# A change to a kernel

A Trainium2 kernel in Tile. Each change is traced through the code before it is run; then its result is given, and at the end why.

## The inputs

The reference program's inputs, by name, type and shape:

~~~text
x: float32 [4, 512, 256]
ctx_1024: float32 [4, 1024, 256]
mask_1x1xSxS2_ik0: int32 [1, 1, 512, 1024]
L0_attn_w_qkv: float32 [256, 3072]
L0_attn_w_o: float32 [1024, 256]
L0_attn_log_p: float32 [16, 1, 1]
L0_attn_log_a: float32 [16, 1, 1]
L0_attn_w1: float32 [32, 32]
L0_attn_b1: float32 [32]
L0_attn_w2: float32 [32, 16]
L0_attn_b2: float32 [16]
L0_xattn_Wq: float32 [256, 256]
L0_xattn_Wk: float32 [256, 256]
L0_xattn_Wv: float32 [256, 256]
L0_xattn_Wo: float32 [256, 256]
L0_xattn_bo: float32 [256]
L0_ffn_Wq: float32 [256, 512]
L0_ffn_Wk: float32 [256, 512]
L0_ffn_Ws: float32 [256, 40]
L0_ffn_Wd: float32 [256, 40]
L0_ffn_Wv: float32 [5, 256, 64]
L0_ffn_Wo: float32 [5, 64, 256]
L1_attn_W_qkv: float32 [768, 256]
L1_attn_W_o: float32 [256, 256]
L1_xattn_w_q: float32 [256, 256]
L1_xattn_b_q: float32 [256]
L1_xattn_w_k: float32 [256, 256]
L1_xattn_b_k: float32 [256]
L1_xattn_w_v: float32 [256, 256]
L1_xattn_b_v: float32 [256]
L1_xattn_w_o: float32 [256, 256]
L1_xattn_b_o: float32 [256]
L1_ffn_gate_w: float32 [32, 256]
L1_ffn_gate_bias: float32 [32]
L1_ffn_w_gate: float32 [32, 128, 256]
L1_ffn_w_up: float32 [32, 128, 256]
L1_ffn_w_down: float32 [32, 256, 128]
L1_ffn_sh_gate: float32 [256, 256]
L1_ffn_sh_up: float32 [256, 256]
L1_ffn_sh_down: float32 [256, 256]
~~~

## The kernel

This version passes the check below. Parts that the changes do not touch are left out, as marked.

~~~python
from contextlib import ExitStack
import numpy as np
import concourse.bass as bass
import concourse.tile as tile
from concourse import mybir
from concourse.masks import make_identity
F32 = mybir.dt.float32
BF16 = mybir.dt.bfloat16
I32 = mybir.dt.int32
AF = mybir.ActivationFunctionType
ALU = mybir.AluOpType
AX = mybir.AxisListType
PSUM = bass.MemoryType.PSUM
P = 128
B, S, D = 4, 512, 256
NT = B * S // P
TB = S // P
SC = 1024
H = 16
FH, FE, FD = 8, 5, 64
E, NX = 32, 34
EPS = 1e-5
BIG = -float(2 ** 30)
NEG = -1e30
class Ctx:
    pass
def t_(pool, shape, dtype, tag, bufs=None):
    return pool.tile(list(shape), dtype, name=tag, tag=tag, bufs=bufs)
def moments(k, work, b):
    nc = k.nc
    mv = t_(work, [P, TB, 2], F32, "ln_mv", 2)
    rstd = t_(work, [P, TB], F32, "ln_rstd", 2)
    def tile_(i):
        st = t_(work, [P, 6], F32, "ln_st", 2)
        nc.vector.bn_stats(out=st, in_=k.x[:, b * TB + i, :])
        nc.vector.bn_aggr(out=mv[:, i, :], in_=st)
    def root():
        nc.vector.tensor_scalar(rstd, mv[:, :, 1], EPS, None, ALU.add)
        nc.gpsimd.tensor_tensor(rstd, rstd, k.mhalf[:, 0:TB], ALU.pow)
    return mv, rstd, [lambda i=i: tile_(i) for i in range(TB)] + [root]
def normed(k, work, b, mv, rstd):
    xn = t_(work, [P, TB, D], F32, "ln_xn", 1)
    for i in range(TB):
        k.nc.vector.tensor_scalar(
            xn[:, i], k.x[:, b * TB + i, :], mv[:, i, 0:1], rstd[:, i : i + 1],
            ALU.subtract, ALU.mult,
        )
    return xn
def transposed(k, xn, xnT, i):
    tp = k.ps()
    for c in range(2):
        k.nc.tensor.transpose(tp[:, c * P : (c + 1) * P], xn[:, i, c * P : (c + 1) * P], k.ident)
    k.nc.scalar.copy(
        xnT[:, :, i * P : (i + 1) * P], tp[:, 0:256].rearrange("p (c t) -> p c t", c=2)
    )
def layernorm_T(k, work, b, xnT):
    mv, rstd, units = moments(k, work, b)
    for u in units:
        u()
    xn = normed(k, work, b, mv, rstd)
    for i in range(TB):
        transposed(k, xn, xnT, i)
def proj(k, out, lhsT, rhs, start=True, stop=True):
    for c in range(2):
        k.nc.tensor.matmul(
            out, lhsT=lhsT(c), rhs=rhs(c), start=start and c == 0, stop=stop and c == 1
        )
def add_to_x(k, tok, y):
    k.nc.vector.tensor_tensor(k.x[:, tok, :], k.x[:, tok, :], y, ALU.add)
def l0_attn(k, a):
    nc = k.nc
    with ExitStack() as ctx:
        wp = ctx.enter_context(k.tc.tile_pool(name="a0_w", bufs=1))
        work = ctx.enter_context(k.tc.tile_pool(name="a0_work", bufs=1))
        dp = ctx.enter_context(k.tc.tile_pool(name="a0_dram", bufs=1, space=bass.MemoryType.DRAM))
        hpp = ctx.enter_context(k.tc.tile_pool(name="a0_hp", bufs=1, space=PSUM))
        ring = ctx.enter_context(k.tc.tile_pool(name="a0_ring", bufs=6, space=PSUM))
# ... lines 78 to 107 left out
        xnTs, scr, sts, shifts, hds = {}, {}, {}, {}, {}
        def norm(b):
            xnTs[b] = t_(work, [P, 2, S], F32, "xnT", 1)
            layernorm_T(k, work, b, xnTs[b])
        def turned(b, side, g):
            w = t_(work, [P, 2, 2, P], F32, "wqk", 3)
            nc.sync.dma_start(out=w, in_=a["l0a_wqk"][:, side, g])
            xnT = xnTs[b]
            tc_ = t_(work, [P, 2, S], F32, "rope_c", 1)
            ts_ = t_(work, [P, 2, S], F32, "rope_s", 1)
            for half in range(2):
                ps = k.ps()
                proj(k, ps, lambda c: w[:, half, c, :], lambda c: xnT[:, c, :])
                nc.vector.tensor_tensor(tc_[:, half], ps, cs[:, 0, :], ALU.mult)
                nc.vector.tensor_tensor(ts_[:, half], ps, cs[:, 1, :], ALU.mult)
            nc.gpsimd.tensor_tensor(qk[:, side, 0, g, :], tc_[:, 0], ts_[:, 1], ALU.subtract)
            nc.gpsimd.tensor_tensor(qk[:, side, 1, g, :], tc_[:, 1], ts_[:, 0], ALU.add)
        def values(b, i, n):
            ps = k.ps()
            proj(
                k, ps, lambda c: xnTs[b][:, c, i * P : (i + 1) * P],
                lambda c: wv[:, c, n * 512 : (n + 1) * 512],
            )
            nc.scalar.copy(v[:, i, n * 512 : (n + 1) * 512], ps)
# ... lines 132 to 157 left out
        def fetch(b, ib):
            n = (ib + 1) * P
            of = scr.pop((b, ib)).rearrange("(q g i) h j -> q (i h) g j", q=4, g=4)
            sts[b, ib] = []
            for q in range(4):
                st = t_(work, [P, 4, S - P + P * (ib % 2)], F32, f"st{ib % 2}", 4)
                nc.sync.dma_start(out=st[:, :, :n], in_=of[q])
                sts[b, ib].append(st)
        def hidden(b, ib, g):
            n = ib * P + 8 * g + 8
            s = sts[b, ib][g // 4][:, g % 4, :]
            hp = t_(hpp, [P, 2, 512], F32, "hp")
            for half in range(2):
                rows = slice(half * 64, half * 64 + 64)
                nc.tensor.matmul(hp[:, half, :n], lhsT=w1s[rows], rhs=s[rows, :n], start=True, stop=True)
            hd = hds[b, ib, g] = t_(work, [P, 2, S], F32, "hd", 2)
            nc.vector.tensor_tensor(hd[:, :, :n], hp[:, :, :n], hk[:, :, S - n :], ALU.add)
            nc.scalar.activation(hd[:, :, :n], hd[:, :, :n], AF.Gelu)
            nc.gpsimd.tensor_tensor(s[:, :n], s[:, :n], kerm[:, S - n :], ALU.add)
# ... lines 177 to 192 left out
        def softmax(b, ib, half):
            shift = shifts.pop((b, ib, half))
            den = t_(work, [P, 8], F32, "den", 2)
            for j in range(8):
                g = half * 8 + j
                n = ib * P + 8 * g + 8
                s = sts[b, ib][g // 4][:, g % 4, :]
                nc.scalar.activation(
                    s[:, :n], s[:, :n], AF.Exp, bias=shift[:, j : j + 1], accum_out=den[:, j : j + 1]
                )
                if g < 15:
                    nc.gpsimd.memset(s[:, n : (ib + 1) * P], 0.0)
            nc.vector.reciprocal(den, den)
            for j in range(8):
                g = half * 8 + j
                n = ib * P + 8 * g + 8
                s = sts[b, ib][g // 4][:, g % 4, :]
                nc.gpsimd.tensor_scalar(s[:, :n], s[:, :n], den[:, j : j + 1], None, ALU.mult)
# ... lines 211 to 236 left out
                        lhsT=v[:, jb, h * 64 : h * 64 + 64], rhs=pj[:, h, :], start=True, stop=True,
                    )
            if jb == 0:
                nc.scalar.copy(oT, op)
            else:
                nc.vector.tensor_tensor(oT, op, oT, ALU.add)
        def rows(b, ib):
            oT = oTs.pop((b, ib))
            sts.pop((b, ib))
            y = k.ps()
            for c in range(8):
                nc.tensor.matmul(
                    y[:, :D], lhsT=oT[:, c, :], rhs=wo[:, c, :], start=c == 0, stop=c == 7
                )
            add_to_x(k, b * TB + ib, y[:, :D])
        def begin_list(b):
            out = [(1.5, lambda: norm(b))]
            return out + [(3.6, lambda s=s, g=g: turned(b, s, g)) for g in range(4) for s in range(2)]
        def value_list(b):
            return [(1.8, lambda i=i, n=n: values(b, i, n)) for i in range(TB) for n in range(2)]
        def score_list(b, ib):
            ng = (4, 2, 1, 1)[ib]
            return [
                (0.45 * (ib + 1) * ng, lambda g=g: scores(b, ib, g, ng)) for g in range(0, 4, ng)
            ]
        def output_list(b, ib, hf):
            out = []
            for jb in range(ib + 1):
                out += [(1.5, lambda jb=jb: turn(b, ib, hf, jb)), (1.5, lambda jb=jb: output(b, ib, hf, jb))]
            for i in range(1, len(out) - 1, 2):
                out[i], out[i + 1] = out[i + 1], out[i]
            if hf:
                out.append((3.5, lambda: rows(b, ib)))
            return out
        with k.tc.manual_schedule(
            engines={mybir.EngineType.PE, mybir.EngineType.Activation}
        ):
            for _, f in begin_list(0) + score_list(0, 0) + score_list(0, 1) + value_list(0):
                f()
            fetch(0, 0)
            first, free, last = [], [], None
            for t, (b, ib) in enumerate(blocks):
                if t + 2 < len(blocks):
                    nb, ni = blocks[t + 2]
                    if ni == 0:
                        free += begin_list(nb)
                    free += score_list(nb, ni)
                fetched = t + 1 == len(blocks)
                gap = 2.6 + 8 * (0.35 + 0.13 * (ib + 1))
                before, due = None, 0.0
                for g in range(16):
                    hidden(b, ib, g)
                    if g == 1 and last:
                        softmax(*last, 1)
                    if g == 9:
                        softmax(b, ib, 0)
                    if g == 4 and last:
                        first += output_list(*last, 1)
                        if ib == 0:
                            first += value_list(b)
                    if g == 5:
                        before = len(first)
                    if g == 13:
                        first += output_list(b, ib, 0)
                    rest = sum(x for x, _ in first + free)
                    if g < 4 and last:
                        rest += 3.0 * blocks[t - 1][1] + 6.5 + 14.0 * (ib == 0)
                    if g < 13:
                        rest += 3.0 * (ib + 1)
                    share = max(1.0, (rest - 14.0 - (0, 2, 1)[(g < 4) + (g < 12)] * 7.0) / (16 - g))
                    due = min(due, 0.0) + (share + 6.0 if g in (3, 11) else share)
                    while due > 0.0 and (free or first):
                        x, f = first.pop(0) if first else free.pop(0)
                        if before:
                            before -= 1
                        f()
                        due -= x
                    if g == 12:
                        while before:
                            first.pop(0)[1]()
                            before -= 1
                    if before == 0 and not fetched:
                        fetch(*blocks[t + 1])
                        fetched = True
                    if g:
                        refined(b, ib, g - 1)
                refined(b, ib, 15)
                last = (b, ib)
            softmax(*last, 1)
            for _, f in first + free + output_list(*last, 1):
                f()
NORM = 2 * TB + 2
class Part:
    def __init__(self, prep, nk, y_rows, causal=False, masked=None):
        self.prep, self.nk, self.y_rows, self.causal, self.masked = prep, nk, y_rows, causal, masked
def heads16(k, work, parts, first, more=()):
    nc = k.nc
    ng = 4 * len(parts)
    part = lambda g: parts[min(g, ng - 1) // 4]
    size = lambda g: part(g).nk // P
    plain = not any(p.causal or p.masked for p in parts)
    late = 1 if plain else 2
    start = [0]
    for g in range(ng):
        start.append(start[-1] + size(g))
    seq = [(g, s) for g in range(ng) for s in range(size(g))]
    total = len(seq)
    slots, pos, ptr = [], {}, 0
    for t in range(total):
        lead = size(seq[min(t + 3, total - 1)][0]) + 2
        while ptr < min(t + lead, total):
            slots.append((None, ptr))
            ptr += 1
        pos[t] = len(slots)
        slots.append((t, ptr if ptr < total else None))
        ptr += ptr < total
    at_first = {u: i for i, (_, u) in enumerate(slots) if u is not None}
    def slot(t):
        return pos[0] + t if t < 0 else pos[t] if t < total else pos[total - 1] + t - total + 1
    batch, mx, q2s, pts, avs, uns, ons, oTs = {}, {}, {}, {}, {}, {}, {}, {}
    def on_pe(g, h):
        return part(g).masked is not None and h >= 2
    def step(t, u, heads):
        pa, pb = {}, {}
        if t:
            g, kb = t
            this = part(g)
            kT, c = batch[g // 4][1], g % 4
            q0 = kb * P if this.causal else 0
            w = S - q0
            if t not in pts:
                pts[t] = t_(work, [P, 4, 512], F32, "pT", 3)
            pT = pts[t]
        if u:
            ug, s = u
            other = part(ug)
            nh = other.nk // 512
            uqT, ukT = batch[ug // 4][:2]
            uc = ug % 4
            qb, kh = ((1, 0, 3, 2)[s], 0) if other.causal else divmod(s, nh)
            uw = (qb + 1) * P if other.causal else 512
            if ug not in mx:
                mx[ug] = t_(work, [P, TB, nh, 4], F32, f"mx{nh}", 3)
        for h in heads:
            if t:
                pa[h] = k.ps()
            if u:
                pb[(h + 2) % 4] = k.ps()
        for h in heads:
            if t:
                rows = slice(h * 32, h * 32 + 32)
                nc.tensor.matmul(
                    pa[h][:, :w], lhsT=kT[rows, c, kb * P : (kb + 1) * P], rhs=q2s[g][rows, q0:],
                    start=True, stop=not on_pe(g, h), tile_position=(h * 32, 0),
                )
            if u:
                r = (h + 2) % 4
                rows = slice(r * 32, r * 32 + 32)
                nc.tensor.matmul(
                    pb[r][:, :uw], lhsT=uqT[rows, uc, qb * P : (qb + 1) * P],
                    rhs=ukT[rows, uc, kh * 512 : kh * 512 + uw],
                    start=True, stop=True, tile_position=(r * 32, 0),
                )
        for h in pa:
            if on_pe(g, h):
                nc.tensor.matmul(
                    pa[h], lhsT=k.identb, rhs=this.masked["mask_kT"][:, kb, :], start=False,
                    stop=True,
                )
        for h in pa:
            nc.scalar.activation(pT[:, h, :w], pa[h][:, :w], AF.Exp)
        if t and this.causal:
            block = pT[:, heads[0] : heads[-1] + 1, 0:P]
            nc.gpsimd.affine_select(
                out=block, in_=block, compare_op=ALU.is_ge, fill=0.0, base=0,
                pattern=[[0, len(heads)], [1, P]], channel_multiplier=-1,
            )
        if t and this.masked and heads[-1] == 3:
            nc.vector.tensor_tensor(
                pT[:, 0:2], pT[:, 0:2],
                this.masked["keep_kT"][:, kb, :].unsqueeze(1).to_broadcast([P, 2, 512]), ALU.min,
            )
        for r in pb:
# ... lines 420 to 428 left out
            nc.vector.tensor_tensor_reduce(
                out=junk[:, :uw], in0=pb[r][:, :uw], in1=mask,
                scale=1.0, scalar=-3.0e38, op0=ALU.add, op1=ALU.max, accum_out=to,
            )
    def lowest(g):
        m = mx.pop(g)
        if part(g).nk > 512:
            m2 = t_(work, [P, TB, 4], F32, "m2", 2)
            nc.vector.tensor_tensor(m2, m[:, :, 0, :], m[:, :, 1, :], ALU.max)
        else:
            m2 = m[:, :, 0, :]
        nc.vector.tensor_scalar(k.m4[g % 2][:, :, :, 16], m2, -1.0, None, ALU.mult)
    def fold(g):
        tp = k.ps()
        for qb in range(TB):
            nc.tensor.transpose(
                tp[:, qb * P : (qb + 1) * P], k.m4[g % 2][:, qb].rearrange("p h e -> p (h e)"),
                k.ident,
            )
        q2s[g] = t_(work, [P, S], F32, "q2", 2)
        nc.vector.tensor_tensor(q2s[g], tp, batch[g // 4][0][:, g % 4, :], ALU.add)
    def output(g, kb):
        v, c = batch[g // 4][2], g % 4
        nkb = size(g)
        q0 = kb * P if part(g).causal else 0
        pT = pts.pop((g, kb))
        if kb == 0:
            avs[g] = t_(k.avp, [P, 512], F32, "av")
        for h in range(4):
            nc.tensor.matmul(
                avs[g][h * 32 : h * 32 + 32, q0:],
                lhsT=v[:, kb, (c * 4 + h) * 32 : (c * 4 + h) * 32 + 32],
                rhs=pT[:, h, : S - q0], start=kb == 0, stop=kb == nkb - 1,
                tile_position=(0, h * 32),
            )
        if kb == nkb - 1:
            uns[g] = t_(work, [P, 512], F32, "un", 1)
            nc.scalar.copy(uns[g], avs.pop(g))
    def divide(g):
        un = uns.pop(g)
        tp = k.ps()
        for qb in range(TB):
            nc.tensor.transpose(tp[:, qb * P : (qb + 1) * P], un[:, qb * P : (qb + 1) * P], k.ident)
        tp = tp.rearrange("p (q h e) -> p q h e", q=TB, h=4)
        rec = t_(work, [P, TB, 4, 1], F32, "rec", 2)
        nc.vector.reciprocal(rec, tp[:, :, :, 16:17])
        if g % 2 == 0:
            ons[g // 2] = t_(work, [P, TB, 8, 16], F32, "on", 1)
        nc.vector.tensor_tensor(
            ons[g // 2][:, :, g % 2 * 4 : g % 2 * 4 + 4, :], tp[:, :, :, 0:16],
            rec.to_broadcast([P, TB, 4, 16]), ALU.mult,
        )
    def turn(g):
        b, c = g // 4, g % 4 // 2
        on = ons.pop(g // 2)
        tp = k.ps()
        for qb in range(TB):
            nc.tensor.transpose(
                tp[:, qb * P : (qb + 1) * P], on[:, qb].rearrange("p h e -> p (h e)"), k.ident
            )
        if c == 0:
            oTs[b] = t_(work, [P, 2, S], F32, "oT", 1)
        nc.scalar.copy(oTs[b][:, c, :], tp)
    def rows(j, i):
        parts[j].y_rows(i, oTs[j][:, :, i * P : (i + 1) * P])
    todo = {}
    def at(i, f, *x):
        todo.setdefault(i, []).append((f, x))
    def begin(j):
        qT, kT, v, units = parts[j].prep()
        batch[j] = qT, kT, v
        return units
    ET = mybir.EngineType
    with k.tc.manual_schedule(engines={ET.PE, ET.DVE, ET.Pool, ET.SP}):
        units = begin(0)
        for u in units[:first]:
            u()
        units = units[first:]
        for i, u in enumerate(units):
            at(i * (pos[0] - 2) // len(units), u)
        for g in range(ng):
            end = slot(start[g + 1] + late)
            at(slot(start[g] - 3), lowest, g)
            at(slot(start[g] - 2), fold, g)
            at(end, divide, g)
            if g % 2:
                at(end + 1, turn, g)
            if g % 4 == 3:
                for i in range(TB):
                    at(end + 2 + i // (1 if size(g) > 4 else 2), rows, g // 4, i)
        for j in range(1, len(parts)):
            i0 = at_first[start[4 * j - 4]] + 1
            i1 = slot(start[4 * j - 4]) + 1
            i2 = at_first[start[4 * j]] - (4 if parts[j].causal else 2)
            def divide_up(j=j, i0=i0, i1=i1, i2=i2):
                units = begin(j)
                for i, u in enumerate(units[:NORM]):
                    at(i0 + i * (i1 - i0) // NORM, u)
                for i, u in enumerate(units[NORM:]):
                    at(i1 + i * (i2 - i1) // (len(units) - NORM), u)
            at(i0 - 1, divide_up)
        for i, u in enumerate(more):
            at(pos[0] + 2 + i * (total - size(0)) // len(more), u)
        for i in range(len(slots) + late + 6):
            t, u = slots[i] if i < len(slots) else (None, None)
            this = seq[t] if t is not None else None
            ahead = seq[u] if u is not None else None
            both = this and ahead
            if this or ahead:
                step(this, ahead, (0, 1) if both else (0, 1, 2, 3))
            done = t - late if t is not None else i - len(slots) + total - late
            if (t is not None or i >= len(slots)) and 0 <= done < total:
                output(*seq[done])
            if both:
                step(this, ahead, (2, 3))
            for f, x in todo.pop(i, ()):
                f(*x)
def pools16(k, ctx, name):
    wp = ctx.enter_context(k.tc.tile_pool(name=name + "_w", bufs=1))
    work = ctx.enter_context(k.tc.tile_pool(name=name + "_work", bufs=1))
    ring = ctx.enter_context(k.tc.tile_pool(name=name + "_ring", bufs=7, space=PSUM))
    k.avp = ctx.enter_context(k.tc.tile_pool(name=name + "_av", bufs=1, space=PSUM))
    k.ps = lambda: t_(ring, [P, 512], F32, "ps")
    return wp, work
def padded(k, wp, nk, a):
    nc = k.nc
    k.m4, bufs = [], []
    for i in range(2):
        k.m4.append(t_(wp, [P, TB, 4, 32], F32, f"m4_{i}"))
        bufs.append((
            t_(wp, [P, 4, S], F32, f"qT{i}"), t_(wp, [P, 4, nk], F32, f"kT{i}"),
            t_(wp, [P, nk // P, 512], F32, f"v{i}"),
        ))
    def preset(i, lo=0, hi=nk):
        qT, kT, v = bufs[i]
        ve = v[:, lo // P : hi // P].rearrange("p b (h e) -> p (b h) e", e=32)
        if i == lo == 0:
            for m4 in k.m4:
                nc.gpsimd.memset(m4, 0.0)
        nc.gpsimd.memset(kT[:, :, lo:hi], 0.0)
        for h in range(4):
            r = h * 32 + 16
            nc.sync.dma_start(out=kT[r : r + 1, :, lo:hi], in_=a["ones"][:, :, lo:hi])
        if lo == 0:
            nc.gpsimd.memset(qT, 0.0)
        nc.gpsimd.memset(ve[:, :, 17:32], 0.0)
        nc.gpsimd.memset(ve[:, :, 16:17], 1.0)
    return bufs, preset
def spread(k, to, of, rows=((0, 0, 16),), eng=None):
    to = to.rearrange("p (c j) n -> p j c n", j=2)
    for h in range(8):
        for a, b, n in rows:
            r = h % 4 * 32 + a
            (eng or k.nc.sync).dma_start(
                out=to[r : r + n, h // 4], in_=of[h * 16 + b : h * 16 + b + n]
            )
def pools(k, ctx, name):
    wp = ctx.enter_context(k.tc.tile_pool(name=name + "_w", bufs=1))
    work = ctx.enter_context(k.tc.tile_pool(name=name + "_work", bufs=1))
    k.big = ctx.enter_context(k.tc.tile_pool(name=name + "_big", bufs=2, space=PSUM))
    k.small = ctx.enter_context(k.tc.tile_pool(name=name + "_small", bufs=2, space=PSUM))
    k.ps = lambda: t_(k.small, [P, 512], F32, "small")
    return wp, work
def load(k, wp, a, name, dtype=F32, eng=None, tag=None):
    w = t_(wp, a[name].shape, dtype, tag or name)
    (eng or k.nc.sync).dma_start(out=w, in_=a[name])
    return w
def l0_xattn(k, a):
    with ExitStack() as ctx:
        wp, work = pools16(k, ctx, "l0x")
        bufs, preset = padded(k, wp, SC, a)
        k.masked, more = masks(k, work, a)
        parts = cross(k, a, "l0x_", wp, work, bufs, preset)
        heads16(k, work, parts, 23, more=more)
def l1_heads(k, a):
    with ExitStack() as ctx:
        wp, work = pools16(k, ctx, "l1")
        bufs, preset = padded(k, wp, SC, a)
        parts = causal(k, a, wp, work, bufs, preset)
        parts += cross(k, a, "l1x_", wp, work, bufs, None, k.masked)
        heads16(k, work, parts, 19)
def cross(k, a, pre, wp, work, bufs, preset, masked=None):
    nc = k.nc
    if True:
        rest = {}
        def fetch(*names):
            for n in names:
                if n == "keep_kT":
                    of = t_(wp, [P, 2560], F32, "held").bitcast(BF16)[:, : SC // P * S]
                    rest[n] = of.rearrange("p (b q) -> p b q", b=SC // P)
                else:
                    rest[n] = t_(wp, masked[n].shape, masked[n].dtype, n)
                nc.sync.dma_start(out=rest[n], in_=masked[n])
        def later():
            for n in ("wk", "wq", "bqk", "wo", "bo", "wv") + ("bv",) * (masked is not None):
                rest[n] = load(k, wp, a, pre + n, tag="l1_wv" if masked and n == "wv" else None)
            if masked:
                fetch("scale", "mask_q")
            else:
                rest["scale"] = t_(wp, [P, S], F32, "scale")
                nc.gpsimd.memset(rest["scale"], 0.25)
        def bias():
            wo = rest["wo"]
            bvb = t_(work, [P, 2, P], F32, "un", 1)
            nc.vector.tensor_copy(bvb, rest["bv"].unsqueeze(2).to_broadcast([P, 2, P]))
            ps = k.ps()
            proj(k, ps[:, :D], lambda c: bvb[:, c, :], lambda c: wo[:, c, :])
            nc.vector.tensor_tensor(rest["bo"], ps[:, :D], rest["bo"], ALU.add)
        def prep(b):
            cT = t_(work, [P, 2, SC], F32, "cT", 1)
            nc.sync.dma_start(out=cT, in_=a["ctxT"][:, b])
            if b == 0:
                later()
            xnT = t_(work, [P, 2, S], F32, "xnT", 1)
            qT, kT, v = bufs[b % 2]
            xs = {}
            mv, rstd, stats = moments(k, work, b)
            def norm():
                if b == 0 and masked:
                    bias()
                xs[0] = normed(k, work, b, mv, rstd)
                xb = k.x[:, b * TB : (b + 1) * TB, :]
                nc.gpsimd.tensor_tensor(xb, xb, rest["bo"].unsqueeze(1).to_broadcast([P, TB, D]), ALU.add)
            def keys(c, n):
                if n == c == 0:
                    xs["k"] = t_(work, [P, 2, SC], F32, "stage", 1)
                cols = slice(n * 256, (n + 1) * 256)
                ps = k.ps()
                proj(
                    k, ps[:, :256], lambda i: rest["wk"][:, i, c * P : (c + 1) * P],
                    lambda i: cT[:, i, cols],
                )
                nc.scalar.activation(
                    xs["k"][:, c, cols], ps[:, :256], AF.Identity, bias=rest["bqk"][:, 2 + c : 3 + c]
                )
                if c and n == SC // 256 - 1:
                    spread(k, kT, xs["k"])
            def values(kb):
                ps = k.ps()
                proj(
                    k, ps[:, :D], lambda i: cT[:, i, kb * P : (kb + 1) * P], lambda i: rest["wv"][:, i, :]
                )
                nc.scalar.copy(
                    v[:, kb, :].rearrange("p (h e) -> p h e", e=32)[:, :, 0:16],
                    ps[:, :D].rearrange("p (h e) -> p h e", e=16),
                )
            def queries(c, n):
                if n == c == 0:
                    xs["q"] = t_(work, [P, 2, S], F32, "stage", 1)
                cols = slice(n * 256, (n + 1) * 256)
                ps = k.ps()
                proj(
                    k, ps[:, :256], lambda i: rest["wq"][:, i, c * P : (c + 1) * P],
                    lambda i: xnT[:, i, cols],
                )
                nc.vector.scalar_tensor_tensor(
                    xs["q"][:, c, cols], ps[:, :256], rest["bqk"][:, c : c + 1], rest["scale"][:, cols],
                    ALU.add, ALU.mult,
                )
                if c and n:
                    spread(k, qT, xs["q"])
                    if masked and b == 0:
                        fetch("mask_kT", "keep_kT")
            turns = [norm] + [lambda i=i: transposed(k, xs[0], xnT, i) for i in range(TB)]
            presets = [lambda: preset(b)] * (b < 2 and preset is not None)
            ks = [lambda c=c, n=n: keys(c, n) for c in range(2) for n in range(SC // 256)]
            if b or masked:
                units = stats + turns + presets + ks
            else:
                units = stats + presets + ks + turns
            units += [lambda c=c, n=n: queries(c, n) for c in range(2) for n in range(2)]
            units += [lambda kb=kb: values(kb) for kb in range(SC // P)]
            return qT, kT, v, units
        def y_rows(b, i, oT):
            y = k.ps()
            proj(k, y[:, :D], lambda c: oT[:, c, :], lambda c: rest["wo"][:, c, :])
            add_to_x(k, b * TB + i, y[:, :D])
        return [
            Part(
                lambda b=b: prep(b), SC, lambda i, oT, b=b: y_rows(b, i, oT),
                masked=rest if masked else None,
            )
            for b in range(B)
        ]
def masks(k, work, a):
    nc = k.nc
    mask_q = t_(k.dp, [P, TB, SC], BF16, "mask_q")
    mask_kT = t_(k.dp, [P, SC // P, S], BF16, "mask_kT")
    keep_kT = t_(k.dp, [P, SC // P, S], BF16, "keep_kT")
    scale = t_(k.dp, [P, S], F32, "scale")
    zero_kT = t_(work, [P, SC // P, S], BF16, "zero_kT", 1)
    big = t_(work, [P, 1, S], BF16, "big", 1)
    held = {}
    def load_(name, i):
        held["mi", i] = t_(work, [P, SC], I32, "mi", 2)
        of = a[name][:, i, :] if name == "mask_q" else a[name][:, 2 * i : 2 * i + 2, :]
        nc.sync.dma_start(out=held["mi", i], in_=of)
    def zeros_q(i):
        m = held["m", i] = t_(work, [P, SC], BF16, "mb", 3)
        nc.gpsimd.tensor_scalar(m, held["mi", i], 0.0, None, ALU.is_equal)
    def none(i):
        n = held["n", i] = t_(work, [P, 1], F32, "none", 2)
        nc.vector.tensor_reduce(n, held["m", i], AX.X, ALU.min)
        nc.vector.tensor_scalar(n, n, -BIG, BIG, ALU.mult, ALU.add)
    def big_q(i):
        nc.gpsimd.tensor_scalar(held["m", i], held["m", i], held["n", i], None, ALU.mult)
    def store_q(i):
        nc.sync.dma_start(out=mask_q[:, i, :], in_=held["m", i])
    def zeros_k(i):
        nc.gpsimd.tensor_scalar(
            zero_kT[:, 2 * i : 2 * i + 2, :].rearrange("p a b -> p (a b)"), held["mi", i], 0.0,
            None, ALU.is_equal,
        )
    def scales():
        ones = t_(work, [P, P], BF16, "ones", 1)
        nc.vector.memset(ones, 1.0)
        ps = k.ps()
        for i in range(SC // P):
            nc.tensor.matmul(
                ps, lhsT=ones, rhs=zero_kT[:, i, :], start=i == 0, stop=i == SC // P - 1
            )
        sc = held["sc"] = t_(work, [P, S], F32, "sc", 1)
        nc.vector.tensor_scalar(sc, ps, SC - 0.5, 0.25, ALU.is_lt, ALU.mult)
        nc.vector.tensor_scalar(big[:, 0, :], sc, 4.0 * BIG, None, ALU.mult)
    def big_k(i):
        m, u = held["m", i], held["u", i] = [t_(work, [P, 2, S], BF16, "mb", 3) for _ in range(2)]
        nc.gpsimd.tensor_tensor(
            m, zero_kT[:, 2 * i : 2 * i + 2, :], big.to_broadcast([P, 2, S]), ALU.mult
        )
        nc.gpsimd.tensor_scalar(u, m, -0.5, 3.0e38, ALU.is_ge, ALU.mult)
    def store_k(i):
        nc.sync.dma_start(out=mask_kT[:, 2 * i : 2 * i + 2, :], in_=held["m", i])
        nc.sync.dma_start(out=keep_kT[:, 2 * i : 2 * i + 2, :], in_=held["u", i])
    units = []
    for i in range(TB):
        units += [lambda i=i: load_("mask_q", i), lambda i=i: zeros_q(i), lambda i=i: none(i)]
        units += [lambda i=i: big_q(i), lambda i=i: store_q(i)]
    for i in range(TB):
        units += [lambda i=i: load_("mask_kT", i), lambda i=i: zeros_k(i)]
    units += [scales, lambda: nc.sync.dma_start(out=scale, in_=held["sc"])]
    for i in range(TB):
        units += [lambda i=i: big_k(i), lambda i=i: store_k(i)]
    return dict(scale=scale, mask_q=mask_q, mask_kT=mask_kT, keep_kT=keep_kT), units
def causal(k, a, wp, work, bufs, preset):
    nc = k.nc
    if True:
        wv = load(k, wp, a, "l1a_wv", tag="l1_wv")
        wo = load(k, wp, a, "l1a_wo")
        both = t_(wp, [P, 2560], F32, "held")
        wqk = both[:, :1024].rearrange("p (i s n) -> p i s n", i=2, s=2)
        tab = both[:, 1024:].rearrange("p (i n) -> p i n", i=3)
        nc.sync.dma_start(out=wqk, in_=a["l1a_wqk"])
        nc.sync.dma_start(out=tab, in_=a["l1a_tab"])
        def prep(b):
            xnT = t_(work, [P, 2, S], F32, "xnT", 1)
            qT, kT, v = bufs[b % 2]
            xs = {}
            mv, rstd, stats = moments(k, work, b)
            def norm():
                xs[0] = normed(k, work, b, mv, rstd)
            def turned(side, half):
                if half == 0:
                    xs["s", side] = t_(work, [P, 2, 2, S], F32, ("stage", "cT")[side], 1)
                st = xs["s", side]
                ps = k.ps()
                proj(
                    k, ps, lambda i: wqk[:, i, side, half * P : (half + 1) * P],
                    lambda i: xnT[:, i, :],
                )
                for own, n in (0, 0), (1, 1 + half):
                    nc.vector.scalar_tensor_tensor(
                        st[:, own, half ^ own], ps, (0.25, 1.0)[side], tab[:, n], ALU.mult, ALU.mult
                    )
            def store(side):
                st = xs["s", side]
                way = xs["w", side] = t_(k.dp, [4, 2, 8, 4, S], F32, "way", 4)
                for half in range(2):
                    nc.gpsimd.tensor_tensor(st[:, 0, half], st[:, 0, half], st[:, 1, half], ALU.add)
                    nc.sync.dma_start(
                        out=way[:, half].rearrange("j i g n -> j (i g) n"), in_=st[:, 0, half]
                    )
            def fetch(side):
                for j in range(4):
                    nc.sync.dma_start(
                        out=(qT, kT)[side][j * 32 : j * 32 + 16, :, 0:S],
                        in_=xs["w", side][j].rearrange("h i g n -> (h i) g n"),
                    )
            def values(i):
                ps = k.ps()
                proj(
                    k, ps[:, :D], lambda c: xnT[:, c, i * P : (i + 1) * P], lambda c: wv[:, c, :]
                )
                nc.scalar.copy(
                    v[:, i, :].rearrange("p (h e) -> p h e", e=32)[:, :, 0:16],
                    ps[:, :D].rearrange("p (h e) -> p h e", e=16),
                )
            units = stats + [norm]
            units += [lambda: preset(b, 0, S)] * (b < 2)
            units += [lambda i=i: transposed(k, xs[0], xnT, i) for i in range(TB)]
            for side in range(2):
                units += [lambda s=side, c=c: turned(s, c) for c in range(2)]
                units += [lambda s=side: store(s)]
            units += [lambda s=side: fetch(s) for side in range(2)]
            units += [lambda i=i: values(i) for i in range(TB)]
            units += [lambda: preset(b, S, SC)] * (b < 2)
            return qT, kT, v, units
        def y_rows(b, i, oT):
            y = k.ps()
            proj(k, y[:, :D], lambda c: oT[:, c, :], lambda c: wo[:, c, :])
            add_to_x(k, b * TB + i, y[:, :D])
        return [
            Part(lambda b=b: prep(b), S, lambda i, oT, b=b: y_rows(b, i, oT), causal=True)
            for b in range(B)
        ]
def top2(k, work, g):
    nc = k.nc
    n = g.shape[1]
    shape = [P, n, FE, FE]
    this, other = g.unsqueeze(3).to_broadcast(shape), g.unsqueeze(2).to_broadcast(shape)
    beats = t_(work, shape, F32, "beats", 2)
    nc.vector.tensor_tensor(beats, other, this, ALU.is_gt)
    ties = t_(work, shape, F32, "ties", 2)
    nc.vector.tensor_tensor(ties, other, this, ALU.is_equal)
    before = k.before5.rearrange("p (a b) -> p a b", a=FE).unsqueeze(1).to_broadcast(shape)
    nc.gpsimd.tensor_tensor(ties, ties, before, ALU.mult)
    nc.gpsimd.tensor_tensor(beats, beats, ties, ALU.add)
    m = t_(work, [P, n, FE], F32, "top2", 2)
    nc.vector.tensor_reduce(m, beats, AX.X, ALU.add)
    nc.vector.tensor_scalar(m, m, 1.5, None, ALU.is_lt)
    return m
def l0_ffn(k, a):
    nc = k.nc
    with ExitStack() as ctx:
        wp, work = pools16(k, ctx, "l0f")
        wqk, wg, wo = (load(k, wp, a, "l0f_" + n) for n in ("wqk", "wg", "wo"))
        k.before5 = load(k, wp, a, "before5")
        batch, prs, dens, pts, avs, uns, os_, zs, zts = ({} for _ in range(9))
        def prep(b):
            xnT = t_(work, [P, 2, S], F32, "xnT", 2)
            qT = t_(work, [P, 4, S], F32, "qT", 2)
            kT = t_(work, [P, 4, S], F32, "kT", 2)
            v = t_(work, [P, TB, FH * FD], F32, "v", 2)
            lg = t_(work, [P, TB * 16, FE], F32, "lg", 2)
            xv = t_(work, [P, TB, FE * FD], F32, "xv", 1)
            sg = t_(work, [P, TB, FH, FE], F32, "sg", 1)
            sel = t_(work, [P, TB * 16, FE], F32, "sel", 2)
            batch[b] = qT, kT, v, sel
            def gates(i):
                ps = k.ps()
                proj(
                    k, ps[:, :400], lambda c: xnT[:, c, i * P : (i + 1) * P], lambda c: wg[:, c, :]
                )
                nc.scalar.copy(
                    lg[:, i * 16 : (i + 1) * 16, :], ps[:, :80].rearrange("p (h e) -> p h e", e=FE)
                )
                nc.scalar.copy(xv[:, i, :], ps[:, 80:400])
            def select():
                nc.scalar.activation(
                    sg.rearrange("p i h e -> p i (h e)"),
                    lg.rearrange("p (i h) e -> p i (h e)", i=TB)[:, :, :40], AF.Sigmoid,
                )
                nc.gpsimd.tensor_copy(sel, top2(k, work, lg))
                nc.gpsimd.tensor_tensor(
                    sg.rearrange("p i h e -> p i (h e)"), sg.rearrange("p i h e -> p i (h e)"),
                    sel.rearrange("p (i h) e -> p i (h e)", i=TB)[:, :, :40], ALU.mult,
                )
            def values(i):
                t = t_(work, [P, FE, FH, FD], F32, "mix", 3)
                for e in range(FE):
                    nc.gpsimd.tensor_tensor(
                        t[:, e],
                        xv[:, i, e * FD : (e + 1) * FD].unsqueeze(1).to_broadcast([P, FH, FD]),
                        sg[:, i, :, e : e + 1].to_broadcast([P, FH, FD]), ALU.mult,
                    )
                nc.gpsimd.tensor_tensor(t[:, 0:2], t[:, 0:2], t[:, 2:4], ALU.add)
                nc.vector.tensor_tensor(t[:, 0], t[:, 0], t[:, 1], ALU.add)
                nc.vector.tensor_tensor(
                    v[:, i, :].rearrange("p (h d) -> p h d", h=FH), t[:, 0], t[:, 4], ALU.add
                )
            def gate():
                for i in range(TB):
                    gates(i)
                select()
                for i in range(TB):
                    values(i)
            def heads(c, side):
                ps = k.ps()
                proj(k, ps, lambda i: wqk[:, i, side, c * P : (c + 1) * P], lambda i: xnT[:, i, :])
                if side == 0:
                    nc.scalar.mul(qT[:, c, :], ps, 0.125)
                else:
                    nc.vector.tensor_copy(kT[:, c, :], ps)
            units = [lambda: layernorm_T(k, work, b, xnT), gate]
            return units + [lambda c=c, s=s: heads(c, s) for c in range(4) for s in range(2)]
        def scores(t, c):
# ... lines 924 to 957 left out
        def output(t, c):
# ... lines 959 to 971 left out
            if c == 3:
                uns[t] = t_(work, [P, 512], F32, "un", 2)
                nc.scalar.copy(uns[t], avs.pop(t))
        def divide(t):
            b, i = divmod(t, TB)
            m = batch[b][3][:, i * 16 + FH : i * 16 + 16, :]
            un = uns.pop(t)
            tp = k.ps()
            for c in range(4):
                nc.tensor.transpose(tp[:, c * P : (c + 1) * P], un[:, c * P : (c + 1) * P], k.ident)
            rec = t_(work, [P, FH, 1], F32, "rec", 2)
            nc.vector.reciprocal(rec[:, :, 0], dens.pop(t))
# ... lines 984 to 998 left out
        def experts(t):
            z = zs.pop(t)
            tp = k.ps()
            for c in range(3):
                n = min(P, FE * FD - c * P)
                nc.tensor.transpose(tp[:n, c * P : (c + 1) * P], z[:, c * P : c * P + n], k.ident)
            zT = zts[t] = t_(work, [P, 3, P], F32, "zT", 2)
            nc.scalar.copy(zT[:, 0:2, :], tp[:, :256].rearrange("p (c t) -> p c t", c=2))
            nc.scalar.copy(zT[:64, 2, :], tp[:64, 256:384])
        def rows(t):
            zT = zts.pop(t)
            y = k.ps()
            for c in range(3):
                n = min(P, FE * FD - c * P)
                nc.tensor.matmul(
                    y[:, :D], lhsT=zT[:n, c, :], rhs=wo[:n, c, :], start=c == 0, stop=c == 2
                )
            add_to_x(k, t, y[:, :D])
        todo = {}
        def at(s, f, *x):
            todo.setdefault(s, []).append((f, x))
# ... lines 1020 to 1028 left out
                def spread(b=b):
                    for i, f in enumerate(prep(b)):
                        at((b - 1) * 16 + 6 + i, f)
# ... lines 1032 to 1044 left out
def l1_ffn(k, a, out):
    nc = k.nc
    ET = mybir.EngineType
    with ExitStack() as ctx:
        wp, work = pools(k, ctx, "l1f")
        accp = ctx.enter_context(k.tc.tile_pool(name="l1f_acc", bufs=1, space=PSUM))
        dp = ctx.enter_context(k.tc.tile_pool(name="l1f_dram", bufs=1, space=bass.MemoryType.DRAM))
        comb = t_(dp, [B, E, S], F32, "comb")
        w = {}
        def fetch(e):
            w[e] = t_(wp, [P, 768], F32, f"w{e}")
            nc.sync.dma_start(out=w[e], in_=a["l1f_w"][e])
        experts = list(range(E, NX)) + list(range(E))
        slots = [(b, e) for b in range(B) for e in experts]
        xnTs, accs, gus, cbs, yTs = {}, {}, {}, {}, {}
        def norm_units(b):
            xnT = xnTs[b] = t_(work, [P, 2, S], F32, "xnT", 2)
            mv, rstd, units = moments(k, work, b)
            xs = {}
            def norm():
                xs[0] = normed(k, work, b, mv, rstd)
            units.append(norm)
            return units + [lambda i=i: transposed(k, xs[0], xnT, i) for i in range(TB)]
        def spread(s):
            b, e = slots[s]
            if e < E:
                cb = cbs[s] = t_(work, [P, S], F32, "cb", 4)
                nc.sync.dma_start(out=cb, in_=comb[b, e : e + 1, :].to_broadcast([P, S]))
        def gate_up(s):
            b, e = slots[s]
            ps = t_(k.big, [P, 2, 512], F32, "big")
            for n in range(2):
                proj(
                    k, ps[:, n, :], lambda c: w[e][:, n * 256 + c * P : n * 256 + c * P + P],
                    lambda c: xnTs[b][:, c, :],
                )
            si = t_(work, [P, 512], F32, "silu", 2)
            nc.scalar.activation(si, ps[:, 0, :], AF.Silu)
            g = gus[s] = t_(work, [P, 512], F32, "gu", 3)
            nc.vector.tensor_tensor(g, ps[:, 1, :], si, ALU.mult)
        def weigh(s):
            if s in cbs:
                nc.gpsimd.tensor_tensor(gus[s], gus[s], cbs.pop(s), ALU.mult)
# ... lines 1088 to 1101 left out
        def y_rows(b, i):
            tp = k.ps()
            for n in range(2):
                nc.tensor.transpose(
                    tp[:, n * P : (n + 1) * P], yTs[b][:, n, i * P : (i + 1) * P], k.ident
                )
            add_to_x(k, b * TB + i, tp[:, :D])
            if i % 2:
                rows = slice(b * TB + i - 1, b * TB + i + 1)
                nc.sync.dma_start(out=out[:, rows], in_=k.x[:, rows])
# ... lines 1112 to 1149 left out
def router(k, work, b, xnT, gw, gb, before8, comb):
    nc = k.nc
    G = 8
    held = {}
    def tile_(name, shape):
        held[name] = t_(work, shape, F32, "r_" + name, 1)
        return held[name]
    def scores():
        ps = k.ps()
        for t in range(TB):
            proj(
                k, ps[:, t * E : (t + 1) * E], lambda c: xnT[:, c, t * P : (t + 1) * P],
                lambda c: gw[:, c, :],
            )
        sc = tile_("sc", [P, TB, E])
        nc.scalar.activation(sc.rearrange("p t e -> p (t e)"), ps[:, : TB * E], AF.Sigmoid)
    def biased():
        sb = tile_("sb", [P, TB, E])
        nc.vector.tensor_tensor(sb, held["sc"], gb.unsqueeze(1).to_broadcast([P, TB, E]), ALU.add)
        held["s4"] = sb.rearrange("p t (g x) -> p (t g) x", x=4)
    def halves():
        s4 = held["s4"]
        nc.vector.tensor_tensor(tile_("hi", [P, TB * G, 2]), s4[:, :, 0:2], s4[:, :, 2:4], ALU.max)
        nc.vector.tensor_tensor(tile_("lo", [P, TB * G, 2]), s4[:, :, 0:2], s4[:, :, 2:4], ALU.min)
    def first():
        hi = held["hi"]
        nc.vector.tensor_tensor(tile_("first", [P, TB * G]), hi[:, :, 0], hi[:, :, 1], ALU.max)
        nc.vector.tensor_tensor(tile_("second", [P, TB * G]), hi[:, :, 0], hi[:, :, 1], ALU.min)
    def second():
        lo, sec = held["lo"], held["second"]
        l1 = tile_("l1", [P, TB * G])
        nc.vector.tensor_tensor(l1, lo[:, :, 0], lo[:, :, 1], ALU.max)
        nc.vector.tensor_tensor(sec, sec, l1, ALU.max)
    def groups():
        gs = tile_("gs", [P, TB, G])
        nc.vector.tensor_tensor(
            gs.rearrange("p t g -> p (t g)"), held["first"], held["second"], ALU.add
        )
    shape = [P, TB, G, G]
    def sides():
        gs = held["gs"]
        return gs.unsqueeze(2).to_broadcast(shape), gs.unsqueeze(3).to_broadcast(shape)
    def beats():
        nc.vector.tensor_tensor(tile_("beats", shape), *sides(), ALU.is_gt)
    def ties():
        nc.vector.tensor_tensor(tile_("ties", shape), *sides(), ALU.is_equal)
    def ties_before():
        before = before8.rearrange("p (a b) -> p a b", a=G).unsqueeze(1).to_broadcast(shape)
        nc.vector.tensor_tensor(held["ties"], held["ties"], before, ALU.mult)
    def beaten():
        nc.vector.tensor_tensor(held["beats"], held["beats"], held["ties"], ALU.add)
    def taken():
        gm = tile_("gm", [P, TB * G, 1])
        nc.vector.tensor_reduce(
            gm[:, :, 0], held["beats"].rearrange("p t a b -> p (t a) b"), AX.X, ALU.add
        )
        nc.vector.tensor_scalar(gm, gm, 3.5, None, ALU.is_lt)
    def masked():
        s4 = held["s4"]
        nc.vector.tensor_tensor(s4, s4, held["gm"].to_broadcast([P, TB * G, 4]), ALU.mult)
    def eight(t):
        if t == 0:
            tile_("rest", [P, TB, E])
        m8 = t_(work, [P, 8], F32, "r_m8", 2)
        nc.vector.max(m8, held["sb"][:, t, :])
        nc.vector.match_replace(
            out=held["rest"][:, t, :], in_to_replace=m8, in_values=held["sb"][:, t, :],
            imm_value=NEG,
        )
    def chosen():
        nc.vector.tensor_tensor(held["rest"], held["rest"], held["sb"], ALU.not_equal)
        nc.vector.tensor_tensor(held["rest"], held["rest"], held["sc"], ALU.mult)
    def total():
        tot = tile_("tot", [P, TB, 1])
        nc.vector.tensor_reduce(tot[:, :, 0], held["rest"], AX.X, ALU.add)
        nc.vector.tensor_scalar(tot, tot, 1e-20, None, ALU.add)
        nc.vector.reciprocal(tot, tot)
    def shares():
        rest = held["rest"]
        nc.vector.tensor_tensor(rest, rest, held["tot"].to_broadcast([P, TB, E]), ALU.mult)
        nc.vector.tensor_scalar(rest, rest, 2.5, None, ALU.mult)
    def turned():
        tp = k.ps()
        for i in range(TB):
            nc.tensor.transpose(tp[:E, i * P : (i + 1) * P], held["rest"][:, i, :], k.ident)
        cT = tile_("cT", [E, S])
        nc.scalar.copy(cT, tp[:E, :])
        nc.sync.dma_start(out=comb[b], in_=cT)
# ... lines 1238 to 1241 left out
def middle(k, a):
    with k.tc.tile_pool(name="masks", bufs=1, space=bass.MemoryType.DRAM) as k.dp:
        l0_xattn(k, a)
        l0_ffn(k, a)
        l1_heads(k, a)
LAYERS = [l0_attn, middle]
def body(tc, a, out, upto=99):
# ... lines 1249 to 1251 left out
    with ExitStack() as ctx:
        const = ctx.enter_context(tc.tile_pool(name="const", bufs=1))
# ... lines 1254 to 1276 left out
def block_diag(w, n):
    r, c = w.shape
    out = np.zeros((n * r, n * c), w.dtype)
    for i in range(n):
        out[i * r : i * r + r, i * c : i * c + c] = w
    return out
def chunks(w):
    return w.reshape(-1, P, w.shape[-1]).transpose(1, 0, 2)
def lay_out(i):
# ... lines 1286 to 1294 left out
    a["l0a_cs"] = np.stack([np.tile(np.cos(ang).T, (4, 1)), np.tile(np.sin(ang).T, (4, 1))], 1)
# ... lines 1296 to 1299 left out
    a["l0a_b1"] = np.tile(i["L0_attn_b1"], 4)[:, None]
    a["l0a_pab"] = np.stack(
        [np.tile(i[n].reshape(-1), 8) for n in ("L0_attn_log_p", "L0_attn_log_a", "L0_attn_b2")], 1
# ... lines 1303 to 1314 left out
    for pre, (name, bq, bk, bo) in pads.items():
# ... lines 1316 to 1318 left out
        a[pre + "bo"] = np.tile(bo[None], (P, 1))
# ... lines 1320 to 1332 left out
    tab = np.tile(np.repeat(np.stack([cos, sin, -sin], 1), 4, 0), (4, 1, 1))
# ... lines 1334 to 1341 left out
    a["before5"] = np.tile(np.tril(np.ones((FE, FE), f), -1).reshape(1, -1), (P, 1))
    a["l1f_gw"] = chunks(i["L1_ffn_gate_w"].T)
    a["l1f_gb"] = np.tile(i["L1_ffn_gate_bias"][None], (P, 1))
    a["l1f_before8"] = np.tile(np.tril(np.ones((8, 8), f), -1).reshape(1, -1), (P, 1))
# ... lines 1346 to 1354 left out
def build(nc, arrays, upto=99):
    a = {
        n: nc.dram_tensor(f"in_{n}", v.shape, mybir.dt.from_np(v.dtype), kind="ExternalInput").ap()
        for n, v in arrays.items()
    }
    out = nc.dram_tensor("out_0", (P, NT, D), F32, kind="ExternalOutput").ap()
    with tile.TileContext(nc) as tc:
        body(tc, a, out, upto)
def kernel(**inputs):
    import concourse.bacc as bacc
    from concourse.bass_utils import run_bass_kernel_spmd
    arrays = lay_out({n: np.asarray(v) for n, v in inputs.items()})
    nc = bacc.Bacc("TRN2", target_bir_lowering=False, num_devices=1)
    build(nc, arrays)
    r = run_bass_kernel_spmd(nc, [{f"in_{n}": v for n, v in arrays.items()}], core_ids=[0])
    y = np.asarray(r.results[0]["out_0"])
    return y.transpose(1, 0, 2).reshape(B, S, D)
~~~

## The check

Each version is built for the chip and then run in the instruction-level simulator with its race detector on. The run must end, and the outputs must be finite and agree with the reference within bounds. A version can fail by a data race, a semaphore race, a deadlock, NaN or inf, wrong values, a read of memory that it has not written, or a refusal by the build. The simulator fills memory that was never written with NaN and refuses most reads of bytes that still belong to an earlier tile. Tile gives a tile its slot at its first write; tiles of one tag take their slots in the order in which the code first writes them, while other ready work may be reordered; a deadlock over slots is found when the kernel is built.

## Change 1, to the kernel above

~~~diff
--- before.py
+++ after.py
@@ -325,7 +325,7 @@
             softmax(*last, 1)
             for _, f in first + free + output_list(*last, 1):
                 f()
-NORM = 2 * TB + 2
+NORM = 2 * TB + 3
 class Part:
     def __init__(self, prep, nk, y_rows, causal=False, masked=None):
         self.prep, self.nk, self.y_rows, self.causal, self.masked = prep, nk, y_rows, causal, masked
@@ -599,14 +599,14 @@
         bufs, preset = padded(k, wp, SC, a)
         k.masked, more = masks(k, work, a)
         parts = cross(k, a, "l0x_", wp, work, bufs, preset)
-        heads16(k, work, parts, 23, more=more)
+        heads16(k, work, parts, 24, more=more)
 def l1_heads(k, a):
     with ExitStack() as ctx:
         wp, work = pools16(k, ctx, "l1")
         bufs, preset = padded(k, wp, SC, a)
         parts = causal(k, a, wp, work, bufs, preset)
         parts += cross(k, a, "l1x_", wp, work, bufs, None, k.masked)
-        heads16(k, work, parts, 19)
+        heads16(k, work, parts, 20)
 def cross(k, a, pre, wp, work, bufs, preset, masked=None):
     nc = k.nc
     if True:
@@ -689,7 +689,7 @@
                     spread(k, qT, xs["q"])
                     if masked and b == 0:
                         fetch("mask_kT", "keep_kT")
-            turns = [norm] + [lambda i=i: transposed(k, xs[0], xnT, i) for i in range(TB)]
+            turns = [norm, lambda: None] + [lambda i=i: transposed(k, xs[0], xnT, i) for i in range(TB)]
             presets = [lambda: preset(b)] * (b < 2 and preset is not None)
             ks = [lambda c=c, n=n: keys(c, n) for c in range(2) for n in range(SC // 256)]
             if b or masked:
@@ -822,7 +822,7 @@
                     v[:, i, :].rearrange("p (h e) -> p h e", e=32)[:, :, 0:16],
                     ps[:, :D].rearrange("p (h e) -> p h e", e=16),
                 )
-            units = stats + [norm]
+            units = stats + [norm, lambda: None]
             units += [lambda: preset(b, 0, S)] * (b < 2)
             units += [lambda i=i: transposed(k, xs[0], xnT, i) for i in range(TB)]
             for side in range(2):
~~~

### Trace

**1. Hunks in order.**
- `NORM` goes from 10 to 11. It divides `i1 - i0` in `divide_up` and splits `units`.
- `l0_xattn` passes `first` as 24 instead of 23.
- `l1_heads` passes `first` as 20 instead of 19.
- `cross`: `turns` gains `lambda: None` between `norm` and the transposes.
- `causal`: the same no-op follows `norm`.

No tile, tag, shape or operand changes. Only the slot in which each unit is issued moves.

**2. Do the counts agree?** In `cross`, `stats` has 4 + 1 = 5 units and `turns` now has 1 + 1 + 4 = 6, so the first 11 end with the last transpose. For l0x part 0: 5 + 1 preset + 8 keys + 6 + 4 queries = 24. For l1 part 0: 5 + 2 + 1 preset + 4 transposes + 2·(2 + 1) + 2 fetches = 20. In both cases the same real work precedes the loop as before, so the constants match the lists.

**3. Is the no-op callable?** `f(*x)` runs with `x` an empty tuple, and `u()` takes nothing. It emits no instruction, so it adds no neighbour on any queue.

**4. Slot table for l1.** There are 16 causal groups of 4 steps and 16 cross groups of 8: `start[g] = 4g` up to 64, `total` = 192. For `t` up to 60, `lead` = 6. At t = 0 six ahead-only slots are appended, so `pos[0]` = 6, and afterwards `pos[t] = t + 6`. At t = 61 `lead` is 10, four more ahead-only slots go in, and `pos[61]` = 71. `at_first[u] = u`. `late` is 2, since the parts are not plain.

**5. Where do the units of a middle part land?** For j = 1: `i0` = 1, `i1` = `pos[0] + 1` = 7, a span of 6. The offsets `i*6//11` are 0,0,1,1,2,2,3,3,4,4,5, where `i*6//10` gave 0,0,1,1,2,3,3,4,4,5. So `norm`, index 5, moves from offset 3 to offset 2. Could `xnT` (one slot) be overwritten early? The previous part's units end before `i2 = at_first[start[4(j-1)]] - 4` (or - 2), and `i0` is one past that `at_first`. That closes it.

**6. j = 4, the first cross part in l1.** `i0` = `at_first[48] + 1` = 49 and `i1` = `pos[48] + 1` = 55. `norm` was at 49 + 30//10 = 52 and is now at 49 + 30//11 = 51. Here `if b == 0 and masked: bias()` is true. `bias` takes `bvb = t_(work, [P, 2, P], F32, "un", 1)`, which shares its single slot with `uns[g] = t_(work, [P, 512], F32, "un", 1)`. Is an `uns` tile alive at slot 51?

**7. What happens in slot 51.** `t` = 45 and `done = t - late` = 43. Group 10 covers 40 to 43, so `output(10, 3)` runs with `kb == nkb - 1`, and `nc.scalar.copy(uns[g], avs.pop(g))` writes the "un" slot. `for f, x in todo.pop(i, ())` runs after that, so `bias` comes next in code order. `divide(10)` is registered at `slot(start[11] + 2)` = `pos[46]` = 52. Its transposes are the readers of `un`, and they are issued a slot later.

**8. The waits.** `nc.vector.tensor_copy(bvb, ...)` is the tile's first write and needs the one "un" slot, which is freed only after `divide(10)`'s transposes. The `proj` in `bias` reads `bvb` on TensorE. `manual_schedule(engines={ET.PE, ET.DVE, ET.Pool, ET.SP})` keeps code order on TensorE and VectorE, and the Trainium skill states that matmuls start and complete in program order. So: transposes of `divide(10)` stand behind `proj`; `proj` waits for `bvb`; `bvb` waits for those transposes. Can the free order of ScalarE break this? The copy into `uns[10]` precedes `bvb` in the order of the tag, so it cannot be put after it.

**9. Why did slot 52 work?** There `divide(10)` was put into `todo[52]` by the loop over `g`, before `divide_up` appended `norm`. The transposes came ahead of `bias`, and the slot could be released. The printed order confirms that the old position was the first safe one.

**10. Remaining places.** `bias` runs nowhere else: in l0x `masked` is None, and later parts have b > 0. The other shifted `norm` calls use `ln_xn`, whose previous readers are a whole part back. Lines left out of `step` touch the mask and `junk` operands, and do not bear on the "un" cycle.

**11. Forecast.** The cycle over the "un" slot in `l1_heads` holds on every schedule permitted by the manual order. It should be found while the kernel is built, as a deadlock.

Verdict before the run: it deadlocks (chance of passing: 3 in 100).

### Result

The version deadlocked.

~~~text
DeadlockException: Deadlock detected!
Tile un_19381 (needed by I-19382, InstTensorCopy from kernel.py::633) is waiting for a slot of tag 'un' (without tag= or offset=, a tile's tag is its name) of pool 'l1_work' (bufs=1); all of that tag's slots are held by un_19361.
If the tiles on a line above must be live at the same time, raise bufs= for their tag or give some of them another tag.
  line 1368, in kernel: build(nc, arrays)
  line 1361, in build: with tile.TileContext(nc) as tc:
~~~

## Trying a fix

Steps 7 and 8 found it: un_19381 is `bvb`, first written by the `InstTensorCopy` I-19382 in `bias`, and un_19361, holding the one slot of "un" in l1_work, is `uns[10]`. A repair must issue `bias` behind `divide(10)`; the added empty unit already falls there.

~~~diff
--- before.py
+++ after.py
@@ -645,7 +645,8 @@
             mv, rstd, stats = moments(k, work, b)
             def norm():
+                xs[0] = normed(k, work, b, mv, rstd)
+            def biased():
                 if b == 0 and masked:
                     bias()
-                xs[0] = normed(k, work, b, mv, rstd)
                 xb = k.x[:, b * TB : (b + 1) * TB, :]
                 nc.gpsimd.tensor_tensor(xb, xb, rest["bo"].unsqueeze(1).to_broadcast([P, TB, D]), ALU.add)
@@ -690,5 +691,5 @@
                     if masked and b == 0:
                         fetch("mask_kT", "keep_kT")
-            turns = [norm, lambda: None] + [lambda i=i: transposed(k, xs[0], xnT, i) for i in range(TB)]
+            turns = [norm, biased] + [lambda i=i: transposed(k, xs[0], xnT, i) for i in range(TB)]
             presets = [lambda: preset(b)] * (b < 2 and preset is not None)
             ks = [lambda c=c, n=n: keys(c, n) for c in range(2) for n in range(SC // 256)]
~~~

The unit at index 6 gets offset 36//11 = 3, slot 52, where `divide(10)` is already registered, so its transposes precede `bias`. `normed` stays at slot 51 and still reads `k.x` before the bias is added. Counts stay at 11, 24 and 20, with no new tile. The next "un" writer is `output(11, 3)` at slot 55, after the `proj`. The remaining risk is a second slot cycle elsewhere, which the unchanged transpose slots of this part make small. Chance of passing: 92 in 100.

The patched version passed the check.

The run confirms that `bias` can run in slot 52, behind `divide(10)`, in the simulator; the patched version was not run on a chip. The patch cures the cycle and keeps all three counts. It gives up an empty unit in `cross`: the no-op's place now does the `bo` work, so the add to `k.x` comes one unit later in each cross part. An empty unit before `norm` would also reach slot 52; it is untested. The sentence "A repair must issue `bias` behind `divide(10)`" is too strict: `bias` in slot 49 or 50, ahead of the write of `uns[10]`, or a tag of its own for `bvb`, would also break this cycle. The first was not run.

## Why change 1 failed

Where `manual_schedule` fixes an engine's order, a tile that waits for another tile's slot is safe only if the holder's last readers on that engine stand in code order before the new tile's first write and consumers there. Before the change this held by list order alone: the loop over `g` put `divide(10)` into slot 52's list before `divide_up` appended `norm`. The offset `30//11` took `norm` out of that list.

On a chip. The build stops while the instructions are being ordered, so no program exists and nothing reaches a chip.

The trace in hindsight. The trace's forecast of a deadlock was right. Steps 6 to 8 decided it.

Step 9 is false in "the old position was the first safe one". `divide(9)` runs at `pos[42]` = 48 and `uns[10]` is written only in 51, so slots 49 and 50 were free too; 52 is the first safe one after 51. The patched version puts `bias` back there.

Step 5's closure, "The previous part's units end before `i2`", does not cover its own j = 1, because part 0 has no `i2`. Its last five units run in slots 0 to 3, and its last `xnT` reader, `values(3)`, is in slot 2. Part 1 first writes `xnT` in slot 5, so the conclusion stands.

Step 10 guesses at the left-out lines of `step`.

To carry over. When a change shifts the slots of scheduled units, recompute, for each tag that can run out of slots, where its tiles are first written and last read. Check that on each engine whose order is fixed the last readers of the tile that holds the slot still come before the new tile's first write and consumers on that engine.
